# A change to a kernel

A Trainium2 kernel in Tile for eight cores. Each change is traced through the code before it is run; then its result is given, and at the end why.

## The inputs

From the reference program:

~~~python
kernel_name = 'mk_seq_preln_d1_jaxref_r4_85e362'
_drawn_inputs = setup_float32
def setup_float32(seed: int=0):
    np.random.seed(seed)
    _w = jnp.asarray
    def _L0_attn_setup():
        import jax, jax.numpy as jnp
        import numpy as np
        B, S, D, H = (2, 512, 256, 16)
        HD = D // H
        key = jax.random.key(0)
        ks = jax.random.split(key, 5)
        return {'x': jax.random.normal(ks[0], (B, S, D), dtype=jnp.float32), 'qkv_w': jax.random.normal(ks[1], (3 * D, D), dtype=jnp.float32) * (1.0 / np.sqrt(D)), 'qkv_b': jax.random.normal(ks[2], (3 * D,), dtype=jnp.float32) * 0.02, 'proj_w': jax.random.normal(ks[3], (D, D), dtype=jnp.float32) * (1.0 / np.sqrt(D)), 'proj_b': jax.random.normal(ks[4], (D,), dtype=jnp.float32) * 0.02}
    _L0_attn_in = _L0_attn_setup()
    def _L0_ffn_setup():
        import jax, jax.numpy as jnp
        import numpy as np
        FP8_MAX = 448.0
        key = jax.random.key(0)
        k_x, k_w, k_b = jax.random.split(key, 3)
        B, S, IN, OUT = (4, 2048, 256, 256)
        x = jax.random.normal(k_x, (B, S, IN), dtype=jnp.float32)
        w_fp32 = jax.random.normal(k_w, (OUT, IN), dtype=jnp.float32)
        weight_fp8 = w_fp32.astype(jnp.float8_e4m3fn).astype(jnp.float32)
        bias = jax.random.normal(k_b, (OUT,), dtype=jnp.float32)
        input_scale = jnp.ones((1,), dtype=jnp.float32)
        weight_scale = jnp.ones((1,), dtype=jnp.float32)
        return {'x': x, 'weight_fp8': weight_fp8, 'bias': bias, 'input_scale': input_scale, 'weight_scale': weight_scale}
    _L0_ffn_in = _L0_ffn_setup()
    _d = {'L0_attn_x': _L0_attn_in['x'], 'L0_attn_qkv_w': _L0_attn_in['qkv_w'], 'L0_attn_qkv_b': _L0_attn_in['qkv_b'], 'L0_attn_proj_w': _L0_attn_in['proj_w'], 'L0_attn_proj_b': _L0_attn_in['proj_b'], 'L0_ffn_weight_fp8': _L0_ffn_in['weight_fp8'], 'L0_ffn_bias': _L0_ffn_in['bias'], 'L0_ffn_input_scale': _L0_ffn_in['input_scale'], 'L0_ffn_weight_scale': _L0_ffn_in['weight_scale']}
    _x0 = _d['L0_attn_x']
    _d['L0_attn_x'] = jax.random.normal(jax.random.fold_in(jax.random.key(0), 1), (16, 512, 256), dtype=_x0.dtype)
    del _x0
    return _d
def setup_float32(seed=0):
    import zlib
    import numpy as np
    out = dict(_drawn_inputs(seed))
    spreads = {}
    factors = {}
    for name, (base, spread) in spreads.items():
        noise = np.random.default_rng([zlib.crc32(name.encode()), seed]).standard_normal(out[name].shape)
        drawn = base * np.exp(spread * noise) if base else spread * noise
        out[name] = jnp.asarray(drawn.astype(out[name].dtype))
    for name, factor in factors.items():
        out[name] = (out[name] * factor).astype(out[name].dtype)
    return out
def setup_inputs():
    return {k: jnp.asarray(v).astype(jnp.bfloat16) for k, v in setup_float32(0).items()}
~~~

## The kernel

This version passes the check below.

~~~python
from contextlib import ExitStack
import numpy as np
import concourse.bass as bass
from concourse import mybir
from concourse.masks import make_identity
F32 = mybir.dt.float32
I32 = mybir.dt.int32
BF16 = mybir.dt.bfloat16
ALU = mybir.AluOpType
ACTF = mybir.ActivationFunctionType
P = 128
S = 512
D = 256
H = 16
NB = 2
NT = S // P
GROUPS = [list(range(8))]
CHUNKS = [(0, 0, 2), (0, 2, 2), (1, 0, 2), (1, 2, 1), (1, 3, 1)]
def input_shard_spec():
    return {"L0_attn_x": (("core_a", "core_b", "hbm"), None, None)}
def kernel(tc, ins, outs):
    nc = tc.nc
    eng = mybir.EngineType
    with ExitStack() as es:
        const = es.enter_context(tc.sbuf_pool(name="const", bufs=1))
        every = [const.tile([P, 8, nq * D], BF16, name=f"every{c}") for c, (_, _, nq) in enumerate(CHUNKS)]
        cc = es.enter_context(
            tc.collective(replica_groups=GROUPS, shared_outs=[e[:] for e in every], sems=len(CHUNKS))
        )
        es.enter_context(tc.manual_schedule(engines={eng.PE, eng.Activation, eng.DVE, eng.Pool}))
        body(tc, nc, es, const, ins, outs[0], every, cc)
def body(tc, nc, es, const, ins, out, every, cc):
    work = es.enter_context(tc.sbuf_pool(name="work", bufs=2))
    small = es.enter_context(tc.sbuf_pool(name="small", bufs=4))
    ptp = es.enter_context(tc.sbuf_pool(name="ptp", bufs=6))
    psS = es.enter_context(tc.psum_pool(name="psS", bufs=3))
    psO = es.enter_context(tc.psum_pool(name="psO", bufs=1))
    psM = es.enter_context(tc.psum_pool(name="psM", bufs=1))
    x_d = ins["L0_attn_x"]
    bt = const.tile([P, P], BF16, name="bt")
    nc.vector.memset(bt[:], 0.0)
    nc.vector.memset(bt[32:64, :].rearrange("p (j i) -> p j i", i=32)[:, :, 16], 1.0)
    ident = const.tile([P, P], BF16, name="ident")
    make_identity(nc, ident[:])
    ones = const.tile([P, P], BF16, name="ones")
    nc.gpsimd.memset(ones[:], 1.0)
    zeros = const.tile([P, 272], BF16, name="zeros")
    nc.gpsimd.memset(zeros[:], 0.0)
    nhalf = const.tile([P, 8], F32, name="nhalf")
    nc.gpsimd.memset(nhalf[:], -0.5)
    wqT = const.tile([P, 2, 2, H, 32], BF16, name="wqT")
    nc.vector.memset(wqT[:], 0.0)
    vaug = [const.tile([P, NT, H, 17], BF16, name=f"vaug{b}") for b in range(NB)]
    for b in range(NB):
        nc.vector.memset(vaug[b][:].rearrange("p t h i -> p (t h) i")[:, :, 16], 1.0)
    x_sb = [const.tile([P, NT, D], BF16, name=f"x{b}") for b in range(NB)]
    wqkv = const.tile([P, 6, D], BF16, name="wqkv")
    wp = const.tile([P, 2, D], BF16, name="wp")
    wf = const.tile([P, 2, D], BF16, name="wf")
    w_d = ins["L0_attn_qkv_w"].rearrange("(c p) d -> p c d", p=P)
    xr = [x_d[b].rearrange("(p t) d -> p t d", p=P) for b in range(NB)]
    qb = ins["L0_attn_qkv_b"]
    nc.sync.dma_start(out=x_sb[0][:, 0:2, :], in_=xr[0][:, 0:2, :])
    nc.scalar.dma_start(out=wqkv[:, 0:4:2, :], in_=w_d[:, 0:4:2, :])
    nc.sync.dma_start(out=x_sb[0][:, 2:4, :], in_=xr[0][:, 2:4, :])
    nc.scalar.dma_start(out=wqkv[:, 4:6, :], in_=w_d[:, 4:6, :])
    nc.sync.dma_start(out=bt[0:4, :].rearrange("g (j i) -> g j i", i=32)[:, :, 0:16],
                      in_=qb[0:D].rearrange("(g j i) -> g j i", j=4, i=16))
    nc.sync.dma_start(out=bt[32:36, :].rearrange("g (j i) -> g j i", i=32)[:, :, 0:16],
                      in_=qb[D : 2 * D].rearrange("(g j i) -> g j i", j=4, i=16))
    nc.sync.dma_start(out=bt[64:66, :], in_=qb[2 * D : 3 * D].rearrange("(k p) -> k p", p=P))
    nc.scalar.dma_start(out=wqkv[:, 1:4:2, :], in_=w_d[:, 1:4:2, :])
    nc.sync.dma_start(out=x_sb[1][:], in_=xr[1])
    nc.sync.dma_start(out=wp[:], in_=ins["L0_attn_proj_w"].rearrange("(c p) d -> p c d", p=P))
    nc.sync.dma_start(out=wf[:], in_=ins["L0_ffn_weight_fp8"].rearrange("(c p) d -> p c d", p=P))
    pb_row = const.tile([1, 2, D], BF16, name="pb_row")
    nc.sync.dma_start(out=pb_row[:, 0, :], in_=ins["L0_attn_proj_b"].rearrange("(o d) -> o d", o=1))
    nc.sync.dma_start(out=pb_row[:, 1, :], in_=ins["L0_ffn_bias"].rearrange("(o d) -> o d", o=1))
    sc_in = const.tile([P, 2], BF16, name="sc_in")
    for i, n in enumerate(("L0_ffn_input_scale", "L0_ffn_weight_scale")):
        nc.sync.dma_start(out=sc_in[:, i : i + 1], in_=ins[n].rearrange("(o d) -> o d", o=1).to_broadcast([P, 1]))
    wvT = const.tile([P, 2, D], BF16, name="wvT")
    wpT = const.tile([P, 2, D], BF16, name="wpT")
    wfT = const.tile([P, 2, D], BF16, name="wfT")
    qT = [const.tile([P, 4, S], BF16, name=f"qT{b}") for b in range(NB)]
    kT = [const.tile([P, 4, S], BF16, name=f"kT{b}") for b in range(NB)]
    xn = [const.tile([P, NT, D], BF16, name=f"xn{b}") for b in range(NB)]
    xnT = [const.tile([P, 2, S], BF16, name=f"xnT{b}") for b in range(NB)]
    xb = [const.tile([P, NT, D], F32, name=f"xb{b}") for b in range(NB)]
    A = [const.tile([P, NT, D], BF16, name=f"A{b}") for b in range(NB)]
    R = const.tile([P, NB, 4, NT, 4], F32, name="R")
    bqk = const.tile([P, P], F32, name="bqk")
    bv = const.tile([P, 2], BF16, name="bv")
    bias_bc = const.tile([P, 2, D], F32, name="bias_bc")
    cs = const.tile([P, 1], F32, name="cs")
    rin = const.tile([P, 1], F32, name="rin")
    def ps(pool, tag, shape, dt=F32):
        return pool.tile(shape, dt, name=tag, tag=tag)
    def norm_stats(srcs, mv):
        for i, s in enumerate(srcs):
            st = small.tile([P, 6], F32, name="st")
            nc.vector.bn_stats(out=st[:], in_=s)
            nc.vector.bn_aggr(out=mv[:, i, :], in_=st[:])
    def rstd(mv, rs, n):
        ve = small.tile([P, n], F32, name="ve")
        nc.vector.tensor_scalar_add(ve[:], mv[:, :, 1], 1e-5)
        nc.gpsimd.tensor_tensor(out=rs, in0=ve[:], in1=nhalf[:, :n], op=ALU.pow)
    mv0 = [const.tile([P, 2, 2], F32, name=f"mv0_{i}") for i in range(4)]
    rs0 = [const.tile([P, 2], F32, name=f"rs0_{i}") for i in range(4)]
    def ln_stats(b, hf):
        i = 2 * b + hf
        norm_stats([x_sb[b][:, 2 * hf + u, :] for u in range(2)], mv0[i])
        rstd(mv0[i], rs0[i][:], 2)
    def ln_norm(b, hf):
        i = 2 * b + hf
        for u in range(2):
            nc.vector.tensor_scalar(
                out=xn[b][:, 2 * hf + u, :], in0=x_sb[b][:, 2 * hf + u, :], scalar1=mv0[i][:, u, 0:1],
                scalar2=rs0[i][:, u : u + 1], op0=ALU.subtract, op1=ALU.mult,
            )
    def ln_T(b, hf, pool, tag):
        pt = ps(pool, tag, [P, 2, 2 * P], BF16)
        for u in range(2):
            for k in range(2):
                nc.tensor.transpose(
                    pt[:, k, u * P : (u + 1) * P], xn[b][:, 2 * hf + u, k * P : (k + 1) * P], ident[:]
                )
        nc.vector.tensor_copy(xnT[b][:, :, hf * D : (hf + 1) * D], pt[:])
    def qk_mm(dst, b, g, qk, c0, n):
        for k in range(2):
            nc.tensor.matmul(
                dst, lhsT=wqT[:, k, qk, 4 * g : 4 * g + 4, :].rearrange("p h i -> p (h i)"),
                rhs=xnT[b][:, k, c0 : c0 + n], start=(k == 0), stop=(k == 1), skip_group_check=True,
            )
    def qk(b, g, hf):
        pq = ps(psM, "m", [P, 2, D])
        for w in range(2):
            qk_mm(pq[:, w, :], b, g, w, hf * D, D)
        for w, dst in ((0, qT[b]), (1, kT[b])):
            nc.vector.tensor_scalar_add(
                dst[:, g, hf * D : (hf + 1) * D], pq[:, w, :], bqk[:, 32 * w + g : 32 * w + g + 1]
            )
    def vproj(b, hf):
        pv = ps(psM, "m", [P, 2, D])
        for u in range(2):
            for k in range(2):
                t = 2 * hf + u
                nc.tensor.matmul(
                    pv[:, u, :], lhsT=xnT[b][:, k, t * P : (t + 1) * P], rhs=wvT[:, k, :], start=(k == 0),
                    stop=(k == 1), skip_group_check=True,
                )
        nc.vector.tensor_copy(
            vaug[b][:, 2 * hf : 2 * hf + 2, :, 0:16], pv[:].rearrange("p t (h i) -> p t h i", i=16)
        )
    def wT_rest(w, wT):
        pt = ps(psM, "m", [P, 2, 2, P], BF16)
        for k in range(2):
            for c in range(2):
                nc.tensor.transpose(pt[:, k, c, :], w[:, c, k * P : (k + 1) * P], ident[:])
        nc.vector.tensor_copy(wT[:].rearrange("p k e -> p (k e)"), pt[:].rearrange("p k c e -> p (k c e)"))
    rows = const.tile([1, 2, D], BF16, name="rows")
    rhi = const.tile([1, D], F32, name="rhi")
    def bias_rows():
        pv = ps(psM, "m", [1, D])
        for k in range(2):
            nc.tensor.matmul(pv[:], lhsT=bv[:, k : k + 1], rhs=wpT[:, k, :], start=(k == 0), stop=(k == 1))
        nc.vector.tensor_add(rhi[:], pv[:], pb_row[:, 0, :])
        nc.vector.tensor_copy(rows[:, 0, :], rhi[:])
        nc.vector.tensor_sub(rows[:, 1, :], rhi[:], rows[:, 0, :])
        sin32 = const.tile([P, 1], F32, name="sin32")
        nc.vector.tensor_copy(sin32[:], sc_in[:, 0:1])
        nc.vector.tensor_mul(cs[:], sc_in[:, 0:1], sc_in[:, 1:2])
        nc.vector.reciprocal(rin[:], sin32[:])
    def bias_all():
        pb = ps(psM, "m", [P, 2, D])
        for i, (lo, hi) in enumerate(((rows[:, 0, :], rows[:, 1, :]), (pb_row[:, 1, :], None))):
            nc.tensor.matmul(pb[:, i, :], lhsT=ones[0:1, :], rhs=lo, start=True, stop=hi is None, skip_group_check=True)
            if hi is not None:
                nc.tensor.matmul(pb[:, i, :], lhsT=ones[0:1, :], rhs=hi, start=False, stop=True, skip_group_check=True)
        nc.vector.tensor_copy(bias_bc[:], pb[:])
        for b in range(NB):
            nc.gpsimd.tensor_tensor(
                out=xb[b][:], in0=x_sb[b][:], in1=bias_bc[:, 0:1, :].to_broadcast([P, NT, D]), op=ALU.add
            )
    rounds = []
    for c, (b, q0, nq) in enumerate(CHUNKS):
        kn = 4 // nq
        for g in range(4):
            for k0 in range(0, NT, kn):
                rounds.append((c, b, q0, nq, g, list(range(k0, k0 + kn))))
    NR = len(rounds)
    s_tiles, p_tiles = {}, {}
    o_tile = [None]
    def scores(r):
        c, b, q0, nq, g, kts = rounds[r]
        ts = [ps(psS, "s", [P, 2, len(kts), nq * P]) for _ in range(2)]
        s_tiles[r] = ts
        for ki, kt in enumerate(kts):
            for j in range(4):
                nc.tensor.matmul(
                    ts[j // 2][:, j % 2, ki, :], lhsT=kT[b][32 * j : 32 * j + 32, g, kt * P : (kt + 1) * P],
                    rhs=qT[b][32 * j : 32 * j + 32, g, q0 * P : (q0 + nq) * P], start=True, stop=True,
                    skip_group_check=True,
                )
    def exps(r):
        p_tiles[r] = []
        for t in s_tiles.pop(r):
            pT = ptp.tile(list(t.shape), BF16, name="pT", tag="pT")
            nc.scalar.activation(pT[:], t[:], ACTF.Exp, scale=0.25)
            p_tiles[r].append(pT)
    def pv(r):
        c, b, q0, nq, g, kts = rounds[r]
        if kts[0] == 0:
            o = ps(psO, "o", [P, nq, 4, 17])
            o_tile[0] = o
            nc.tensor.matmul(
                o[:].rearrange("p a b c -> p (a b c)"), lhsT=zeros[:, 0:P], rhs=zeros[:, 0 : nq * 68], start=True,
                stop=False, skip_group_check=True,
            )
        o = o_tile[0]
        pts = p_tiles.pop(r)
        for j in range(4):
            for ki, kt in enumerate(kts):
                for q in range(nq):
                    nc.tensor.matmul(
                        o[:, q, j, :], lhsT=pts[j // 2][:, j % 2, ki, q * P : (q + 1) * P],
                        rhs=vaug[b][:, kt, 4 * g + j, :], start=False, stop=(kt == NT - 1), skip_group_check=True,
                    )
        if kts[-1] == NT - 1:
            rr = R[:, b, g, q0 : q0 + nq, :]
            nc.vector.reciprocal(rr, o[:, :, :, 16])
            nc.vector.tensor_tensor(
                out=A[b][:, q0 : q0 + nq, 64 * g : 64 * g + 64].rearrange("p t (j i) -> p t j i", i=16),
                in0=o[:, :, :, 0:16], in1=rr.unsqueeze(3).to_broadcast([P, nq, 4, 16]), op=ALU.mult,
            )
    def post(c):
        b, q0, nq = CHUNKS[c]
        n = nq * P
        aT = work.tile([P, 2, n], BF16, name=f"aT{nq}")
        x1 = work.tile([P, nq, D], F32, name=f"x1{nq}")
        x1b = work.tile([P, nq, D], F32, name=f"x1b{nq}")
        y = work.tile([P, nq, D], F32, name=f"y{nq}")
        cc_ = work.tile([P, nq, D], F32, name=f"c{nq}")
        xq = work.tile([P, nq, D], BF16, name=f"xq{nq}")
        xqT = work.tile([P, 2, n], BF16, name=f"xqT{nq}")
        res = const.tile([P, nq, D], BF16, name=f"res{c}")
        def transposes(src, t0):
            pt = ps(psM, "m", [P, 2, n], BF16)
            for u in range(nq):
                for k in range(2):
                    nc.tensor.transpose(pt[:, k, u * P : (u + 1) * P], src[:, t0 + u, k * P : (k + 1) * P], ident[:])
            return pt
        def linear(lT, wT):
            pp = ps(psM, "m", [P, nq, D])
            for u in range(nq):
                for k in range(2):
                    nc.tensor.matmul(
                        pp[:, u, :], lhsT=lT[:, k, u * P : (u + 1) * P], rhs=wT[:, k, :], start=(k == 0),
                        stop=(k == 1), skip_group_check=True,
                    )
            return pp
        def s1():
            pt = transposes(A[b], q0)
            nc.vector.tensor_copy(aT[:], pt[:])
        mv = small.tile([P, nq, 2], F32, name=f"mv{nq}")
        rs = small.tile([P, nq], F32, name=f"rs{nq}")
        rs2 = small.tile([P, nq], F32, name=f"rsb{nq}")
        def s2():
            pp = linear(aT, wpT)
            nc.vector.tensor_add(x1[:], pp[:], xb[b][:, q0 : q0 + nq, :])
            norm_stats([x1[:, u, :] for u in range(nq)], mv)
            rstd(mv, rs[:], nq)
            nc.gpsimd.tensor_tensor(
                out=x1b[:], in0=x1[:], in1=bias_bc[:, 1:2, :].to_broadcast([P, nq, D]), op=ALU.add
            )
        def s3():
            nc.vector.tensor_scalar_mul(rs2[:], rs[:], rin[:])
            for u in range(nq):
                nc.vector.tensor_scalar(
                    out=y[:, u, :], in0=x1[:, u, :], scalar1=mv[:, u, 0:1], scalar2=rs2[:, u : u + 1],
                    op0=ALU.subtract, op1=ALU.mult,
                )
            nc.vector.tensor_scalar(
                out=cc_[:].bitcast(I32), in0=y[:].bitcast(I32), scalar1=0x7F800000, scalar2=0x00400000,
                op0=ALU.bitwise_and, op1=ALU.bitwise_or,
            )
            nc.vector.tensor_scalar(
                out=cc_[:], in0=cc_[:], scalar1=1.5 * 2.0**-6, scalar2=2.0**20, op0=ALU.max, op1=ALU.mult
            )
        def s4():
            nc.vector.tensor_add(y[:], y[:], cc_[:])
            nc.vector.tensor_sub(xq[:], y[:], cc_[:])
        def s5():
            pt = transposes(xq, 0)
            nc.vector.tensor_scalar(out=xqT[:], in0=pt[:], scalar1=448.0, scalar2=-448.0, op0=ALU.min, op1=ALU.max)
        def s6():
            pp = linear(xqT, wfT)
            nc.vector.scalar_tensor_tensor(
                out=res[:], in0=pp[:], scalar=cs[:], in1=x1b[:], op0=ALU.mult, op1=ALU.add
            )
            inc = cc.remote_dma_broadcast_einops(
                every[c][:], res[:].rearrange("p t d -> p (t d)"), remote_sem=cc.sems[c], repeat="R p f -> S p R f"
            )
            cc.wait_inc(cc.sems[c], inc, acquire=[every[c][:]])
            dst = out.rearrange("(r b) (p t) d -> b p r t d", b=NB, p=P)[b][:, :, q0 : q0 + nq, :]
            nc.sync.dma_start(out=dst.rearrange("p r t d -> p r (t d)"), in_=every[c][:])
        return [s1, s2, s3, s4, s5, s6]
    pt = ps(psS, "s", [P, 2, 2, P], BF16)
    for k in range(2):
        for i in range(2):
            nc.tensor.transpose(pt[:, k, i, :], wqkv[:, 2 * i, k * P : (k + 1) * P], ident[:])
    for k in range(2):
        nc.scalar.copy(wqT[:, k, :, 0:8, 0:16], pt[:, k].rearrange("p a (h i) -> p a h i", i=16))
    ln_stats(0, 0)
    ln_norm(0, 0)
    ln_T(0, 0, psS, "s")
    pbt = ps(psO, "o", [P, P], BF16)
    nc.tensor.transpose(pbt[:], bt[:], ident[:])
    nc.scalar.copy(bqk[:], pbt[:])
    nc.scalar.copy(bv[:], pbt[:, 64:66])
    pq = ps(psS, "s", [P, 2, S])
    for w in range(2):
        qk_mm(pq[:, w, 0:D], 0, 0, w, 0, D)
    nc.vector.tensor_scalar_add(qT[0][:, 0, 0:D], pq[:, 0, 0:D], bqk[:, 0:1])
    nc.scalar.activation(kT[0][:, 0, 0:D], pq[:, 1, 0:D], ACTF.Identity, bias=bqk[:, 32:33])
    ln_stats(0, 1)
    ln_norm(0, 1)
    ln_T(0, 1, psM, "m")
    scores(0)
    pt = ps(psO, "o", [P, 2, 2, P], BF16)
    for k in range(2):
        for i in range(2):
            nc.tensor.transpose(pt[:, k, i, :], wqkv[:, 4 + i, k * P : (k + 1) * P], ident[:])
    nc.vector.tensor_copy(wvT[:].rearrange("p k e -> p (k e)"), pt[:].rearrange("p k c e -> p (k c e)"))
    def wqk1():
        pt = ps(psM, "m", [P, 2, 2, P], BF16)
        for k in range(2):
            for i in range(2):
                nc.tensor.transpose(pt[:, k, i, :], wqkv[:, 2 * i + 1, k * P : (k + 1) * P], ident[:])
        for k in range(2):
            nc.vector.tensor_copy(wqT[:, k, :, 8:16, 0:16], pt[:, k].rearrange("p a (h i) -> p a h i", i=16))
    def ln1(hf):
        ln_stats(1, hf)
    def ln1n(hf):
        ln_norm(1, hf)
        ln_T(1, hf, psM, "m")
    pre = {0: [lambda: qk(0, 0, 1)]}
    fill = {r: [] for r in range(NR + 40)}
    fill[0] = [lambda: vproj(0, 0), lambda: qk(0, 1, 0)]
    fill[1] = [lambda: qk(0, 1, 1), lambda: vproj(0, 1)]
    fill[2] = [wqk1, lambda: qk(0, 2, 0), lambda: qk(0, 2, 1)]
    fill[3] = [lambda: qk(0, 3, 0), lambda: qk(0, 3, 1)]
    fill[4] = [lambda: wT_rest(wp, wpT), lambda: wT_rest(wf, wfT)]
    fill[5] = [bias_rows, lambda: ln1(0)]
    fill[6] = [bias_all, lambda: ln1n(0)]
    fill[7] = [lambda: ln1(1)]
    fill[8] = [lambda: ln1n(1), lambda: vproj(1, 0)]
    later = [lambda: vproj(1, 1)] + [(lambda g=g, hf=hf: qk(1, g, hf)) for g in range(4) for hf in range(2)]
    r = 9
    for f in later:
        fill[r].append(f)
        r += 1
    ends = {}
    for r, (c, *_) in enumerate(rounds):
        ends[c] = r
    posts = []
    for c in range(len(CHUNKS) - 1):
        for i, f in enumerate(post(c)):
            fill[ends[c] + 2 + i].insert(0, f)
    for r in range(NR):
        exps(r)
        for f in pre.get(r, []):
            f()
        if r + 1 < NR:
            scores(r + 1)
        fs = fill.pop(r)
        for f in fs[:1]:
            f()
        if r > 0:
            pv(r - 1)
        for f in fs[1:]:
            f()
    pv(NR - 1)
    last = post(len(CHUNKS) - 1)
    rest = [f for r in sorted(fill) for f in fill[r]]
    for f in rest + last:
        f()
~~~

## The check

Each version is built for the chip and then run in the instruction-level simulator with its race detector on. The run must end, and the outputs must be finite and agree with the reference within bounds. A version can fail by a data race, a semaphore race, a deadlock, NaN or inf, wrong values, a read of memory that it has not written, or a refusal by the build. The simulator fills memory that was never written with NaN and refuses most reads of bytes that still belong to an earlier tile. Tile gives a tile its slot at its first write; tiles of one tag take their slots in the order in which the code first writes them, while other ready work may be reordered; a deadlock over slots is found when the kernel is built.

## Change 1, to the kernel above

~~~diff
--- before.py
+++ after.py
@@ -39,20 +39,6 @@
     x_d = ins["L0_attn_x"]
     bt = const.tile([P, P], BF16, name="bt")
     nc.vector.memset(bt[:], 0.0)
-    nc.vector.memset(bt[32:64, :].rearrange("p (j i) -> p j i", i=32)[:, :, 16], 1.0)
-    ident = const.tile([P, P], BF16, name="ident")
-    make_identity(nc, ident[:])
-    ones = const.tile([P, P], BF16, name="ones")
-    nc.gpsimd.memset(ones[:], 1.0)
-    zeros = const.tile([P, 272], BF16, name="zeros")
-    nc.gpsimd.memset(zeros[:], 0.0)
-    nhalf = const.tile([P, 8], F32, name="nhalf")
-    nc.gpsimd.memset(nhalf[:], -0.5)
-    wqT = const.tile([P, 2, 2, H, 32], BF16, name="wqT")
-    nc.vector.memset(wqT[:], 0.0)
-    vaug = [const.tile([P, NT, H, 17], BF16, name=f"vaug{b}") for b in range(NB)]
-    for b in range(NB):
-        nc.vector.memset(vaug[b][:].rearrange("p t h i -> p (t h) i")[:, :, 16], 1.0)
     x_sb = [const.tile([P, NT, D], BF16, name=f"x{b}") for b in range(NB)]
     wqkv = const.tile([P, 6, D], BF16, name="wqkv")
     wp = const.tile([P, 2, D], BF16, name="wp")
@@ -62,15 +48,15 @@
     qb = ins["L0_attn_qkv_b"]
     nc.sync.dma_start(out=x_sb[0][:, 0:2, :], in_=xr[0][:, 0:2, :])
     nc.scalar.dma_start(out=wqkv[:, 0:4:2, :], in_=w_d[:, 0:4:2, :])
+    nc.scalar.dma_start(out=wqkv[:, 1:4:2, :], in_=w_d[:, 1:4:2, :])
     nc.sync.dma_start(out=x_sb[0][:, 2:4, :], in_=xr[0][:, 2:4, :])
     nc.scalar.dma_start(out=wqkv[:, 4:6, :], in_=w_d[:, 4:6, :])
-    nc.sync.dma_start(out=bt[0:4, :].rearrange("g (j i) -> g j i", i=32)[:, :, 0:16],
-                      in_=qb[0:D].rearrange("(g j i) -> g j i", j=4, i=16))
-    nc.sync.dma_start(out=bt[32:36, :].rearrange("g (j i) -> g j i", i=32)[:, :, 0:16],
-                      in_=qb[D : 2 * D].rearrange("(g j i) -> g j i", j=4, i=16))
-    nc.sync.dma_start(out=bt[64:66, :], in_=qb[2 * D : 3 * D].rearrange("(k p) -> k p", p=P))
-    nc.scalar.dma_start(out=wqkv[:, 1:4:2, :], in_=w_d[:, 1:4:2, :])
-    nc.sync.dma_start(out=x_sb[1][:], in_=xr[1])
+    for par in range(2):
+        nc.sync.dma_start(
+            out=bt[par:4:2, :].rearrange("G (i e) -> G i e", i=4)[:, :, 16 * par : 16 * par + 16],
+            in_=qb[0:D].rearrange("(G i q e) -> q G i e", G=2, i=4, q=2)[par],
+        )
+    nc.sync.dma_start(out=bt[32:36, :], in_=qb[D : 3 * D].rearrange("(k p) -> k p", p=P))
     nc.sync.dma_start(out=wp[:], in_=ins["L0_attn_proj_w"].rearrange("(c p) d -> p c d", p=P))
     nc.sync.dma_start(out=wf[:], in_=ins["L0_ffn_weight_fp8"].rearrange("(c p) d -> p c d", p=P))
     pb_row = const.tile([1, 2, D], BF16, name="pb_row")
@@ -79,17 +65,32 @@
     sc_in = const.tile([P, 2], BF16, name="sc_in")
     for i, n in enumerate(("L0_ffn_input_scale", "L0_ffn_weight_scale")):
         nc.sync.dma_start(out=sc_in[:, i : i + 1], in_=ins[n].rearrange("(o d) -> o d", o=1).to_broadcast([P, 1]))
+    nc.sync.dma_start(out=x_sb[1][:], in_=xr[1])
+    ident = const.tile([P, P], BF16, name="ident")
+    make_identity(nc, ident[:])
+    nhalf = const.tile([P, 8], F32, name="nhalf")
+    nc.gpsimd.memset(nhalf[:], -0.5)
+    zeros = const.tile([P, 272], BF16, name="zeros")
+    nc.gpsimd.memset(zeros[:], 0.0)
+    ones = const.tile([P, P], BF16, name="ones")
+    nc.gpsimd.memset(ones[:], 1.0)
+    wqT = const.tile([P, 2, 4, 4, 32], BF16, name="wqT")
+    nc.vector.memset(wqT[:], 0.0)
+    vaug = [const.tile([P, NT, H, 17], BF16, name=f"vaug{b}") for b in range(NB)]
+    for b in range(NB):
+        nc.vector.memset(vaug[b][:].rearrange("p t h i -> p (t h) i")[:, :, 16], 1.0)
+    wkT = const.tile([P, 2, D], BF16, name="wkT")
     wvT = const.tile([P, 2, D], BF16, name="wvT")
     wpT = const.tile([P, 2, D], BF16, name="wpT")
     wfT = const.tile([P, 2, D], BF16, name="wfT")
     qT = [const.tile([P, 4, S], BF16, name=f"qT{b}") for b in range(NB)]
-    kT = [const.tile([P, 4, S], BF16, name=f"kT{b}") for b in range(NB)]
+    kT = [const.tile([P, 2, S], BF16, name=f"kT{b}") for b in range(NB)]
     xn = [const.tile([P, NT, D], BF16, name=f"xn{b}") for b in range(NB)]
     xnT = [const.tile([P, 2, S], BF16, name=f"xnT{b}") for b in range(NB)]
     xb = [const.tile([P, NT, D], F32, name=f"xb{b}") for b in range(NB)]
     A = [const.tile([P, NT, D], BF16, name=f"A{b}") for b in range(NB)]
     R = const.tile([P, NB, 4, NT, 4], F32, name="R")
-    bqk = const.tile([P, P], F32, name="bqk")
+    bqk = const.tile([P, 36], F32, name="bqk")
     bv = const.tile([P, 2], BF16, name="bv")
     bias_bc = const.tile([P, 2, D], F32, name="bias_bc")
     cs = const.tile([P, 1], F32, name="cs")
@@ -97,9 +98,10 @@
     def ps(pool, tag, shape, dt=F32):
         return pool.tile(shape, dt, name=tag, tag=tag)
     def norm_stats(srcs, mv):
-        for i, s in enumerate(srcs):
-            st = small.tile([P, 6], F32, name="st")
+        sts = [small.tile([P, 6], F32, name="st") for _ in srcs]
+        for st, s in zip(sts, srcs):
             nc.vector.bn_stats(out=st[:], in_=s)
+        for i, st in enumerate(sts):
             nc.vector.bn_aggr(out=mv[:, i, :], in_=st[:])
     def rstd(mv, rs, n):
         ve = small.tile([P, n], F32, name="ve")
@@ -118,30 +120,45 @@
                 out=xn[b][:, 2 * hf + u, :], in0=x_sb[b][:, 2 * hf + u, :], scalar1=mv0[i][:, u, 0:1],
                 scalar2=rs0[i][:, u : u + 1], op0=ALU.subtract, op1=ALU.mult,
             )
-    def ln_T(b, hf, pool, tag):
-        pt = ps(pool, tag, [P, 2, 2 * P], BF16)
+    def ln_norm_pool(b, hf):
+        i = 2 * b + hf
+        nm = const.tile([P, 2], F32, name=f"nm{i}")
+        nc.gpsimd.tensor_tensor(out=nm[:], in0=mv0[i][:, :, 0], in1=rs0[i][:], op=ALU.mult)
+        nc.gpsimd.tensor_scalar(out=nm[:], in0=nm[:], scalar1=-1.0, scalar2=0.0, op0=ALU.mult, op1=ALU.add)
         for u in range(2):
+            nc.gpsimd.tensor_scalar(
+                out=xn[b][:, 2 * hf + u, :], in0=x_sb[b][:, 2 * hf + u, :], scalar1=rs0[i][:, u : u + 1],
+                scalar2=nm[:, u : u + 1], op0=ALU.mult, op1=ALU.add,
+            )
+    def ln_T(b, ts, pool, tag):
+        pt = ps(pool, tag, [P, 2, len(ts) * P], BF16)
+        for u, t in enumerate(ts):
             for k in range(2):
-                nc.tensor.transpose(
-                    pt[:, k, u * P : (u + 1) * P], xn[b][:, 2 * hf + u, k * P : (k + 1) * P], ident[:]
-                )
-        nc.vector.tensor_copy(xnT[b][:, :, hf * D : (hf + 1) * D], pt[:])
-    def qk_mm(dst, b, g, qk, c0, n):
+                nc.tensor.transpose(pt[:, k, u * P : (u + 1) * P], xn[b][:, t, k * P : (k + 1) * P], ident[:])
+        nc.vector.tensor_copy(xnT[b][:, :, ts[0] * P : (ts[-1] + 1) * P], pt[:])
+    def proj_mm(dst, b, w, c0, n):
+        kind, g = w
         for k in range(2):
+            lhsT = wqT[:, k, g].rearrange("p i e -> p (i e)") if kind == "q" else wkT[:, k, g * P : (g + 1) * P]
             nc.tensor.matmul(
-                dst, lhsT=wqT[:, k, qk, 4 * g : 4 * g + 4, :].rearrange("p h i -> p (h i)"),
-                rhs=xnT[b][:, k, c0 : c0 + n], start=(k == 0), stop=(k == 1), skip_group_check=True,
-            )
-    def qk(b, g, hf):
-        pq = ps(psM, "m", [P, 2, D])
-        for w in range(2):
-            qk_mm(pq[:, w, :], b, g, w, hf * D, D)
-        for w, dst in ((0, qT[b]), (1, kT[b])):
-            nc.vector.tensor_scalar_add(
-                dst[:, g, hf * D : (hf + 1) * D], pq[:, w, :], bqk[:, 32 * w + g : 32 * w + g + 1]
-            )
-    def vproj(b, hf):
-        pv = ps(psM, "m", [P, 2, D])
+                dst, lhsT=lhsT, rhs=xnT[b][:, k, c0 : c0 + n], start=(k == 0), stop=(k == 1), skip_group_check=True
+            )
+    def proj_dst(b, w, c0, n):
+        kind, g = w
+        return (qT if kind == "q" else kT)[b][:, g, c0 : c0 + n], (bqk[:, g : g + 1] if kind == "q" else bqk[:, 32 + g : 33 + g])
+    def qk(b, items):
+        pq = ps(psM, "m", [P, S])
+        o = 0
+        for w, c0, n in items:
+            proj_mm(pq[:, o : o + n], b, w, c0, n)
+            o += n
+        o = 0
+        for w, c0, n in items:
+            dst, bias = proj_dst(b, w, c0, n)
+            nc.vector.tensor_scalar_add(dst, pq[:, o : o + n], bias)
+            o += n
+    def vproj(b, hf, pool=psM, tag="m"):
+        pv = ps(pool, tag, [P, 2, D])
         for u in range(2):
             for k in range(2):
                 t = 2 * hf + u
@@ -152,12 +169,16 @@
         nc.vector.tensor_copy(
             vaug[b][:, 2 * hf : 2 * hf + 2, :, 0:16], pv[:].rearrange("p t (h i) -> p t h i", i=16)
         )
-    def wT_rest(w, wT):
-        pt = ps(psM, "m", [P, 2, 2, P], BF16)
+    def w_T(pt, w, cs_):
         for k in range(2):
-            for c in range(2):
-                nc.tensor.transpose(pt[:, k, c, :], w[:, c, k * P : (k + 1) * P], ident[:])
-        nc.vector.tensor_copy(wT[:].rearrange("p k e -> p (k e)"), pt[:].rearrange("p k c e -> p (k c e)"))
+            for i, c in enumerate(cs_):
+                nc.tensor.transpose(pt[:, k, i, :], w[:, c, k * P : (k + 1) * P], ident[:])
+    def wpf_T():
+        pt = ps(psM, "m", [P, 2, 2, 2, P], BF16)
+        w_T(pt[:, 0], wp, (0, 1))
+        w_T(pt[:, 1], wf, (0, 1))
+        for i, wT in enumerate((wpT, wfT)):
+            nc.vector.tensor_copy(wT[:].rearrange("p k e -> p (k e)"), pt[:, i].rearrange("p k c e -> p (k c e)"))
     rows = const.tile([1, 2, D], BF16, name="rows")
     rhi = const.tile([1, D], F32, name="rhi")
     def bias_rows():
@@ -198,7 +219,7 @@
         for ki, kt in enumerate(kts):
             for j in range(4):
                 nc.tensor.matmul(
-                    ts[j // 2][:, j % 2, ki, :], lhsT=kT[b][32 * j : 32 * j + 32, g, kt * P : (kt + 1) * P],
+                    ts[j // 2][:, j % 2, ki, :], lhsT=kT[b][32 * j : 32 * j + 32, g // 2, kt * P : (kt + 1) * P],
                     rhs=qT[b][32 * j : 32 * j + 32, g, q0 * P : (q0 + nq) * P], start=True, stop=True,
                     skip_group_check=True,
                 )
@@ -224,13 +245,15 @@
                 for q in range(nq):
                     nc.tensor.matmul(
                         o[:, q, j, :], lhsT=pts[j // 2][:, j % 2, ki, q * P : (q + 1) * P],
-                        rhs=vaug[b][:, kt, 4 * g + j, :], start=False, stop=(kt == NT - 1), skip_group_check=True,
+                        rhs=vaug[b][:, kt, 8 * (g // 2) + 2 * j + g % 2, :], start=False, stop=(kt == NT - 1), skip_group_check=True,
                     )
         if kts[-1] == NT - 1:
             rr = R[:, b, g, q0 : q0 + nq, :]
             nc.vector.reciprocal(rr, o[:, :, :, 16])
             nc.vector.tensor_tensor(
-                out=A[b][:, q0 : q0 + nq, 64 * g : 64 * g + 64].rearrange("p t (j i) -> p t j i", i=16),
+                out=A[b][:, q0 : q0 + nq, P * (g // 2) : P * (g // 2) + P].rearrange("p t (j s i) -> p t j s i", s=2, i=16)[
+                    :, :, :, g % 2, :
+                ],
                 in0=o[:, :, :, 0:16], in1=rr.unsqueeze(3).to_broadcast([P, nq, 4, 16]), op=ALU.mult,
             )
     def post(c):
@@ -288,8 +311,9 @@
                 out=cc_[:], in0=cc_[:], scalar1=1.5 * 2.0**-6, scalar2=2.0**20, op0=ALU.max, op1=ALU.mult
             )
         def s4():
-            nc.vector.tensor_add(y[:], y[:], cc_[:])
-            nc.vector.tensor_sub(xq[:], y[:], cc_[:])
+            e = nc.vector if c == len(CHUNKS) - 1 else nc.gpsimd
+            e.tensor_tensor(out=y[:], in0=y[:], in1=cc_[:], op=ALU.add)
+            e.tensor_tensor(out=xq[:], in0=y[:], in1=cc_[:], op=ALU.subtract)
         def s5():
             pt = transposes(xq, 0)
             nc.vector.tensor_scalar(out=xqT[:], in0=pt[:], scalar1=448.0, scalar2=-448.0, op0=ALU.min, op1=ALU.max)
@@ -305,83 +329,83 @@
             dst = out.rearrange("(r b) (p t) d -> b p r t d", b=NB, p=P)[b][:, :, q0 : q0 + nq, :]
             nc.sync.dma_start(out=dst.rearrange("p r t d -> p r (t d)"), in_=every[c][:])
         return [s1, s2, s3, s4, s5, s6]
-    pt = ps(psS, "s", [P, 2, 2, P], BF16)
-    for k in range(2):
-        for i in range(2):
-            nc.tensor.transpose(pt[:, k, i, :], wqkv[:, 2 * i, k * P : (k + 1) * P], ident[:])
-    for k in range(2):
-        nc.scalar.copy(wqT[:, k, :, 0:8, 0:16], pt[:, k].rearrange("p a (h i) -> p a h i", i=16))
+    for G in range(2):
+        pt = ps(psS, "s", [P, 2, 2, P], BF16)
+        w_T(pt, wqkv, (G, 2 + G))
+        for par in range(2):
+            nc.scalar.copy(
+                wqT[:, :, 2 * G + par, :, 16 * par : 16 * par + 16],
+                pt[:, :, 0, :].rearrange("p k (i s e) -> p k i s e", i=4, s=2)[:, :, :, par, :],
+            )
+        nc.scalar.copy(wkT[:, :, G * P : (G + 1) * P], pt[:, :, 1, :])
     ln_stats(0, 0)
     ln_norm(0, 0)
-    ln_T(0, 0, psS, "s")
-    pbt = ps(psO, "o", [P, P], BF16)
-    nc.tensor.transpose(pbt[:], bt[:], ident[:])
+    ln_stats(0, 1)
+    ln_T(0, (0, 1), psM, "m")
+    pbt = ps(psO, "o", [P, 36], BF16)
+    nc.tensor.transpose(pbt[:], bt[0:36, :], ident[0:36, 0:36])
     nc.scalar.copy(bqk[:], pbt[:])
-    nc.scalar.copy(bv[:], pbt[:, 64:66])
+    nc.scalar.copy(bv[:], pbt[:, 34:36])
     pq = ps(psS, "s", [P, 2, S])
-    for w in range(2):
-        qk_mm(pq[:, w, 0:D], 0, 0, w, 0, D)
-    nc.vector.tensor_scalar_add(qT[0][:, 0, 0:D], pq[:, 0, 0:D], bqk[:, 0:1])
-    nc.scalar.activation(kT[0][:, 0, 0:D], pq[:, 1, 0:D], ACTF.Identity, bias=bqk[:, 32:33])
-    ln_stats(0, 1)
+    proj_mm(pq[:, 0, 0:D], 0, ("q", 0), 0, D)
+    proj_mm(pq[:, 1, 0:D], 0, ("k", 0), 0, D)
+    dst, bias = proj_dst(0, ("k", 0), 0, D)
+    nc.scalar.activation(dst, pq[:, 1, 0:D], ACTF.Identity, bias=bias)
+    dst, bias = proj_dst(0, ("q", 0), 0, D)
+    nc.vector.tensor_scalar_add(dst, pq[:, 0, 0:D], bias)
     ln_norm(0, 1)
-    ln_T(0, 1, psM, "m")
+    pt = ps(psS, "s", [P, 2, 2, P], BF16)
+    w_T(pt, wqkv, (4, 5))
+    nc.scalar.copy(wvT[:].rearrange("p k e -> p (k e)"), pt[:].rearrange("p k c e -> p (k c e)"))
     scores(0)
-    pt = ps(psO, "o", [P, 2, 2, P], BF16)
-    for k in range(2):
-        for i in range(2):
-            nc.tensor.transpose(pt[:, k, i, :], wqkv[:, 4 + i, k * P : (k + 1) * P], ident[:])
-    nc.vector.tensor_copy(wvT[:].rearrange("p k e -> p (k e)"), pt[:].rearrange("p k c e -> p (k c e)"))
-    def wqk1():
-        pt = ps(psM, "m", [P, 2, 2, P], BF16)
-        for k in range(2):
-            for i in range(2):
-                nc.tensor.transpose(pt[:, k, i, :], wqkv[:, 2 * i + 1, k * P : (k + 1) * P], ident[:])
-        for k in range(2):
-            nc.vector.tensor_copy(wqT[:, k, :, 8:16, 0:16], pt[:, k].rearrange("p a (h i) -> p a h i", i=16))
-    def ln1(hf):
-        ln_stats(1, hf)
-    def ln1n(hf):
-        ln_norm(1, hf)
-        ln_T(1, hf, psM, "m")
-    pre = {0: [lambda: qk(0, 0, 1)]}
+    ln_T(0, (2, 3), psM, "m")
+    def f(fn, *args):
+        return lambda: fn(*args)
+    q, k = (lambda g: ("q", g)), (lambda g: ("k", g))
     fill = {r: [] for r in range(NR + 40)}
-    fill[0] = [lambda: vproj(0, 0), lambda: qk(0, 1, 0)]
-    fill[1] = [lambda: qk(0, 1, 1), lambda: vproj(0, 1)]
-    fill[2] = [wqk1, lambda: qk(0, 2, 0), lambda: qk(0, 2, 1)]
-    fill[3] = [lambda: qk(0, 3, 0), lambda: qk(0, 3, 1)]
-    fill[4] = [lambda: wT_rest(wp, wpT), lambda: wT_rest(wf, wfT)]
-    fill[5] = [bias_rows, lambda: ln1(0)]
-    fill[6] = [bias_all, lambda: ln1n(0)]
-    fill[7] = [lambda: ln1(1)]
-    fill[8] = [lambda: ln1n(1), lambda: vproj(1, 0)]
-    later = [lambda: vproj(1, 1)] + [(lambda g=g, hf=hf: qk(1, g, hf)) for g in range(4) for hf in range(2)]
-    r = 9
-    for f in later:
-        fill[r].append(f)
-        r += 1
-    ends = {}
-    for r, (c, *_) in enumerate(rounds):
-        ends[c] = r
-    posts = []
+    def later(r, fn, *args):
+        fill[r].append(lambda: fn(*args))
+    pre = {0: [f(qk, 0, [(k(0), D, D), (q(1), 0, D)])]}
+    later(0, vproj, 0, 0, psO, "o")
+    later(1, qk, 0, [(k(1), 0, S)])
+    later(2, vproj, 0, 1)
+    later(2, qk, 0, [(q(2), 0, D), (q(3), 0, D)])
+    later(4, qk, 0, [(q(0), D, D), (q(1), D, D)])
+    later(5, qk, 0, [(q(2), D, D), (q(3), D, D)])
+    later(6, wpf_T)
+    later(7, bias_rows)
+    later(8, bias_all)
+    later(4, ln_stats, 1, 0)
+    later(5, ln_norm_pool, 1, 0)
+    later(6, ln_stats, 1, 1)
+    later(7, ln_norm_pool, 1, 1)
+    later(11, ln_T, 1, (0, 1, 2, 3), psM, "m")
+    later(12, qk, 1, [(k(0), 0, S)])
+    later(14, qk, 1, [(q(0), 0, D), (q(1), 0, D)])
+    later(15, vproj, 1, 0)
+    later(16, vproj, 1, 1)
+    later(17, qk, 1, [(k(1), 0, S)])
+    later(18, qk, 1, [(q(2), 0, D), (q(3), 0, D)])
+    later(19, qk, 1, [(q(0), D, D), (q(1), D, D)])
+    later(20, qk, 1, [(q(2), D, D), (q(3), D, D)])
+    at = [(9, 10, 11, 12, 13, 14), (17, 18, 19, 20, 21, 22), (25, 26, 27, 28, 29, 30), (29, 30, 31, 32, 33, 34)]
     for c in range(len(CHUNKS) - 1):
-        for i, f in enumerate(post(c)):
-            fill[ends[c] + 2 + i].insert(0, f)
+        for r, fn in zip(at[c], post(c)):
+            fill[r].insert(0, fn)
     for r in range(NR):
         exps(r)
-        for f in pre.get(r, []):
-            f()
+        for fn in pre.get(r, []):
+            fn()
         if r + 1 < NR:
             scores(r + 1)
         fs = fill.pop(r)
-        for f in fs[:1]:
-            f()
+        for fn in fs[:1]:
+            fn()
         if r > 0:
             pv(r - 1)
-        for f in fs[1:]:
-            f()
+        for fn in fs[1:]:
+            fn()
     pv(NR - 1)
-    last = post(len(CHUNKS) - 1)
-    rest = [f for r in sorted(fill) for f in fill[r]]
-    for f in rest + last:
-        f()
+    rest = [fn for r in sorted(fill) for fn in fill[r]]
+    for fn in rest + post(len(CHUNKS) - 1):
+        fn()
~~~

### Trace

1. Hunks in order.
- bt's `1.0` memset goes. ident, ones, zeros, nhalf, wqT and vaug move below the DMAs. wqT becomes [P,2,4,4,32], and wkT is new.
- wqkv's odd-chunk load moves up. bt's bias layout changes. The x_sb[1] load moves later.
- kT becomes [P,2,S] and bqk [P,36].
- norm_stats takes all its `st` tiles first. `ln_norm_pool` is new, and ln_T takes a list of tiles.
- proj_mm, proj_dst and qk(items) replace qk_mm and qk. vproj gets a pool argument. wpf_T replaces wT_rest.
- scores, pv and A get new indices. s4 moves to Pool for c<4.
- The prologue and the fill table are rewritten.

2. Head layout. qT's group g = 2G+par holds one head per 32 partitions. kT's group G holds 8 packed heads, so strip j has heads 8G+2j and 8G+2j+1. Does the contraction over 32 rows mix two heads? It does not if qT's other 16 rows are zero. `nc.vector.memset(wqT[:], 0.0)` zeroes the weights, and the copies fill only `[:, :, 2 * G + par, :, 16 * par : 16 * par + 16]`. The source `(i s e)` with s=par gives column 32i+16par+e, which is head 8G+2i+par. Its shape [P,2,4,16] equals the destination's. The bias must also be zero in the other rows, which step 3 checks.

3. Bias. `bt[par:4:2, :]` names partitions par and par+2, so row g = 2G+par for G=0,1. Columns 32i+16par+e receive qb[128G+32i+16par+e], and both sides are [2,4,16]. The remaining columns keep the zero memset, so qT's unused rows are exactly 0. The dropped 1.0 only fed kT's row 16, which met a zero q row.
`bt[32:36]` receives qb[256:768] as 4 rows: 32 and 33 are k, 34 and 35 are v. proj_dst reads `bqk[:, 32 + g : 33 + g]`, and bv reads `pbt[:, 34:36]`, so the columns agree.
A partition step of 2 occurs only in a DMA, in dim 0, which is where the Trainium skill's DMA page says the partition is taken from; its one-row rule is for compute operands. The transpose takes in [36,128] with a 36x36 identity to out [128,36]. The even count and unit step keep every 2-byte pair on an aligned word.

4. Head to V and to A. pv uses `8 * (g // 2) + 2 * j + g % 2`. For g=0 the heads are 0,2,4,6; for g=1 they are 1,3,5,7; for g=3 they are 9,11,13,15. A's columns are 128(g//2)+32j+16(g%2)+i, which is 16 times that head plus i. The four groups cover all 256 columns once.

5. PSUM. Scores tiles are [P,2,2,256] or [P,2,4,128] F32, 4096 bytes, so psS takes 3x2 = 6 banks. psO's largest is vproj at 2048 bytes, 1 bank. In psM, wpf_T is 1024 bf16 = 2048 bytes, ln_T over four tiles is 2x512x2 = 2048, and qk is 512x4 = 2048, so 1 bank. The total is 8.
In qk two items share a bank, and the second's `start` clears the bits. Is the first's sum still open? proj_mm runs k=0,1 to the end before the next item, so its group is finished.

6. Prologue. psS slots: G=0, G=1, pq, then wvT's pt reuses the first. scores(0)'s two tiles need the slots of G=1 and pq. Their readers (the `nc.scalar.copy` lines, the Identity activation on bank 1 and the DVE add on bank 0) are all issued earlier, and none of them depends on scores(0). psM: the first ln_T's copy precedes the second ln_T. psO: pbt is read by two scalar copies before vproj(0,0). No cycle appears.
wkT is written for both G before the first proj_mm. DVE issues wqT's memset ahead of ACT's copies into it.

7. Producers before readers. Rounds: c0 is 0-7, c1 8-15, c2 16-23, c3 24-27, c4 28-31.
- scores(1), issued in r=0, needs k(0) columns 256:512. `pre[0]` supplies them, after ln_T(0,(2,3)). q(1), for scores(2), is there too.
- scores(4), in r=3, needs k(1) from fill 1 and q(2) from fill 2. The rounds of c1, from scores(8) in r=7, need the q upper halves from fills 4 and 5.
- scores(16), in r=15 ahead of fill 15, needs k(0) from 12 and q(0) from 14, both after ln_T in 11. scores(20), in r=19, needs k(1) from 17 and q(2) from 18. The rounds of c3 and c4, from scores(24) in r=23, need upper halves from 19 and 20.
- pv(0), in r=1, needs vproj(0,0) from 0. pv(1), in r=2, needs vproj(0,1), which is the first entry of fill 2 and so runs before pv. pv(16), in r=17, has vproj(1,0) from 15; pv(17) has vproj(1,1) from 16.
Is vproj's use of psO inside an open o group? It is in r=0, and the first o is taken in r=1.

8. Posts. c0's last pv is pv(7) in r=8, and s1 runs at 9. c1: pv(15) at 16, s1 at 17. c2: pv(23) at 24, s1 at 25. c3: pv(27) at 28, s1 at 29. wpT comes from 6, rin from 7 and bias_bc and xb from 8, all before s2 at 10. In r=29 the list is s1 of c3, then s5 of c2. Each takes psM and copies it out within itself. c3's s4 to s6 fall in 32-34, run by `rest` ahead of `post(4)`. Work tags have 2 slots, and each third use comes after the first post's s6.

9. Pool work. ln_norm_pool reads mv0 and rs0 of index 2 and 3. Stats are in fills 4 and 6, norms in 5 and 7, and ln_T in 11. The algebra is x*rs - mean*rs, equal to the subtract-then-multiply form up to fp32 rounding. nm is named once per i. All operands are in SBUF, and the two pointer scalars are both F32.
s4 on Pool: y and cc_ are SBUF F32. The GPSIMD page says its ordinary elementwise path computes in fp32, so the round-by-addition still works. y is read by the second instruction on the same partitions, which is the same core, and Tile tracks the dependency. xq feeds s5 a round later.

10. `st` tiles: two live at once, four slots, each released by bn_aggr. Names: the body-level `q`, `k` and `f` are not free variables of the nested functions, whose loops bind their own. `later` binds fn and args per call. In s4, `c` is post's parameter. SBUF: kT and wqT shrink by more than wkT's 1 KiB adds.

11. No fault was followed to an end. The riskiest new access is the 32-row contraction of packed kT with half-empty qT strips; bt's and wqT's zero memsets close it. Some residual doubt stays on builder acceptance of the strided-partition DMA and the Pool tensor_scalar with pointers. The forecast is a pass.

Verdict before the run: it passes the check (chance of passing: 86 in 100).

### Result

The version passed the check.

## Why change 1 passed

A near version read memory that it had not written, or went out of bounds:

~~~text
concourse.bass_interp.WorkerFailure: Worker process crashed during simulation: 1 (exit code 1), 2 (exit code 1), 3 (exit code 1), 4 (exit code 1), 5 (exit code 1), 6 (exit code 1), 7 (exit code 1), 8 (exit code 1)
Worker 1 raised RuntimeError: Attempt to read data for sbuf tensor qT0_170 (id: 30) accessed memory that's uninitialized
(The other workers' errors are in this exception's `raised`, and on stderr.)
~~~

From that version to this one:

~~~diff
--- before.py
+++ after.py
@@ -368,7 +368,7 @@
     pre = {0: [f(qk, 0, [(k(0), D, D), (q(1), 0, D)])]}
     later(0, vproj, 0, 0, psO, "o")
-    later(1, vproj, 0, 1)
-    later(2, qk, 0, [(k(1), 0, S)])
-    later(3, qk, 0, [(q(2), 0, D), (q(3), 0, D)])
+    later(1, qk, 0, [(k(1), 0, S)])
+    later(2, vproj, 0, 1)
+    later(2, qk, 0, [(q(2), 0, D), (q(3), 0, D)])
     later(4, qk, 0, [(q(0), D, D), (q(1), D, D)])
     later(5, qk, 0, [(q(2), D, D), (q(3), D, D)])
~~~

The narrowest place is the fill table. In each trip the loop calls `scores(r + 1)` before any entry of `fill[r]`, so a projection placed in `fill[r]` can serve `scores(r + 2)` at the earliest. With `nq` = 2 each group takes two rounds, so `scores(4)` is the first of group 2. It is issued in trip 3 and reads `qT[0][:, 2, 0:256]`. `later(2, qk, 0, [(q(2), 0, D), (q(3), 0, D)])` writes those columns in trip 2.

The near version had `later(3, qk, 0, [(q(2), 0, D), (q(3), 0, D)])`, so the write came after the read in program order. In straight code, and without a manual dependency, Tile makes a read wait for its data only on writes traced before it. The message names `qT0` as uninitialized; it gives no instruction, but only `scores` reads `qT0`, and in the near version `scores(4)` is the only round of batch 0 whose q columns are written after it. The other lines that differ still meet their readers there: k(1) in fill 2 ahead of `scores(4)`, and `vproj(0, 1)` in fill 1 ahead of `pv(1)`.

The move leaves `vproj(0, 1)` first in `fill[2]`, where `fs[:1]` runs it before `pv(1)`, which reads V tiles 2 and 3 in trip 2. The deciding rule, producer before reader in program order, comes from the code's loop, and the message confirms it.

The trace in hindsight. Step 7 decided it: "scores(4), in r=3, needs k(1) from fill 1 and q(2) from fill 2" names the two projections that the near version had one trip later, where k(1) was still in time and q(2) was not, and the step also noticed that `vproj(0, 1)` as first entry precedes `pv(1)`. Step 11's doubt about the builder accepting the strided-partition DMA and the Pool `tensor_scalar` with pointer scalars is settled for the build and simulator by the pass; the chip was not run.

To carry over. When projections are rescheduled in a software-pipelined loop, list for each reader the trip that issues it and whether it stands before or after that trip's fill entries, then check that every slice's writer comes earlier in program order.
